# A change to a kernel

A Trainium2 kernel in Tile for eight cores. Each change is traced through the code before it is run; then its result is given, and at the end why.

## The inputs

From the reference program:

~~~python
kernel_name = 'mk_sandwich_d1_jaxref_r4_ea11cb'
~~~

The reference program's inputs, by name, type and shape, before any split over the cores:

~~~text
L0_attn_x: bfloat16 [4, 2048, 256]
L0_attn_weight_qkv: bfloat16 [256, 768]
L0_attn_out_w: bfloat16 [256, 256]
L0_attn_out_b: bfloat16 [256]
L0_ffn_W_r: bfloat16 [256, 256]
L0_ffn_W_k: bfloat16 [256, 256]
L0_ffn_W_v: bfloat16 [256, 256]
L0_ffn_mu_r: bfloat16 [256]
L0_ffn_mu_k: bfloat16 [256]
~~~

## The kernel

This version passes the check below.

~~~python
import numpy as np
import concourse.bass as bass
from concourse import mybir
from concourse.libnrt import PhysicalAddress, get_dma_mask_from_physical, logical_to_physical_core_id
F32 = mybir.dt.float32
BF16 = mybir.dt.bfloat16
I32 = mybir.dt.int32
ACT = mybir.ActivationFunctionType
ALU = mybir.AluOpType
AX = mybir.AxisListType
PE, DVE, POOL, ACTE, SP = (mybir.EngineType.PE, mybir.EngineType.DVE, mybir.EngineType.Pool,
                           mybir.EngineType.Activation, mybir.EngineType.SP)
def input_shard_spec():
    return {"L0_attn_x": (("core_a", "core_b"), "hbm", None)}
def route(arm, target):
    base = arm.logical - arm.logical % 8
    odd = arm.node_id_4 & 1
    src = logical_to_physical_core_id(arm.logical, odd, trn_type="TRN2")
    dst = logical_to_physical_core_id(base + target, odd, trn_type="TRN2")
    return PhysicalAddress.from_phys(dst).pnc, arm.pa.rid, get_dma_mask_from_physical(src, dst)
def engines(mask):
    return bin(mask).count("1")
KEYS = {
    'st16a': 58.9, 'mv16a': 47, 'st10a': 53.2, 'st12a': 61.7, 'st13a': 62.5, 'wT0a': 59, 'wT3a': -99,
    'vo6a': -129.5, 'q0a': -93.8, 'q2a': -130, 'acc1b': 24, 'acc1c': 3, 's24a': 23.5, 'acc2c': -1002.1,
    's29a': 27.5, 's30a': 12.5, 'b0a': -998.8, 'k0a': 22.5, 'k1b': 27, 'k2b': 27, 'r2b': -1004.6, 'v2a': 17.5,
    'y2a': 17.5,
}
class Plan:
    LATENCY = {(PE, PE): 0.0, (DVE, DVE): 0.127, (ACTE, ACTE): 0.153, (POOL, DVE): 0.08, (POOL, POOL): 0.1}
    def __init__(self, slots, free, keys, patience):
        self.keys, self.patience, self.counts = keys, patience, {}
        self.slots = {tag: [None] * n for tag, n in slots.items()}
        self.free = dict(free)
        self.ops, self.writers, self.users, self.tags = [], {}, {}, {}
    def given(self, t, *names):
        for name in names:
            self.writers[name] = [dict(eng=None, end=t)]
    def op(self, eng, dur, key, fn, r=(), w=(), new=None, lag=0.0, other=None):
        o = dict(ways=[(eng, dur, fn)] + ([other] if other else []), key=key, new=new, lag=lag, end=None, n=len(self.ops),
                 deps=[d for name in r for d in self.writers[name]])
        if new:
            self.tags[new[0]] = new[1]
            w = tuple(w) + (new[0],)
        for name in w:
            self.writers.setdefault(name, []).append(o)
        if w:
            name = w[0] if isinstance(w[0], str) else "%s%s" % w[0]
            self.counts[name] = self.counts.get(name, -1) + 1
            o["label"] = name + "abcdefgh"[self.counts[name]]
            o["key"] = self.keys.get(o["label"], key)
        for name in set(r) | set(w):
            if name in self.tags:
                self.users.setdefault(name, []).append(o)
        self.ops.append(o)
    def ready(self, o, eng):
        t = self.free.get(eng, 0.0)
        for d in o["deps"]:
            if d["end"] is None:
                return None
            gap = 0.0 if d["eng"] is None else self.LATENCY.get((d["eng"], eng), 0.2 if d["eng"] == PE else 0.16)
            t = max(t, d["end"] + o["lag"] + gap)
        if o["new"]:
            for d in self.users.get(self.slots[o["new"][1]][0], ()):
                if d["end"] is None:
                    return None
                t = max(t, d["end"] + (0.0 if d["eng"] == eng else 0.16))
        return t
    def emit(self):
        todo, done = self.ops, []
        self.ops = []
        while todo:
            cands = []
            for o in todo:
                ways = [(t + way[1], t, way) for way in o["ways"] for t in (self.ready(o, way[0]),) if t is not None]
                if ways:
                    cands.append(min(ways, key=lambda v: v[:2]) + (o,))
            _, first, way, f = min(cands, key=lambda c: (c[1], c[3]["key"]))
            on_pe, others, margin = self.patience[0]
            limit = first + (on_pe if way[0] == PE else others) * way[1]
            _, start, way, o = min((c for c in cands if c[2][0] == way[0] and
                                    (c[1] <= first or c[1] < limit and c[3]["key"] < f["key"] - margin)),
                                   key=lambda c: (c[3]["key"], c[3]["n"]))
            o["eng"], o["start"], o["end"], o["fn"] = way[0], start, start + way[1], way[2]
            self.free[o["eng"]] = o["end"]
            if o["new"]:
                q = self.slots[o["new"][1]]
                q.pop(0)
                q.append(o["new"][0])
            todo.remove(o)
            done.append(o)
        self.patience = self.patience[1:]
        for o in sorted(done, key=lambda o: o["start"]):
            o["fn"]()
def kernel(tc, ins, outs):
    nc = tc.nc
    x = ins["L0_attn_x"]
    out = outs[0]
    EPS = 1e-5
    ORDER = [4, 5, 6, 7, 0, 1, 2, 3]
    Q_LIMIT = 3.0
    UNIT = 2.0 ** -10
    eps_col = [207.0 / 4096.0]
    eps_col.append(round((256.0 * EPS - eps_col[0] ** 2) ** 0.5 * 2 ** 14) / 2 ** 14)
    with (
        tc.sbuf_pool(name="sb", bufs=1) as sb,
        tc.sbuf_pool(name="wk", bufs=8) as wk,
        tc.sbuf_pool(name="pp", bufs=6) as pp,
        tc.psum_pool(name="ps", bufs=2) as ps,
        tc.psum_pool(name="pm", bufs=4) as pm,
    ):
        xk_o = sb.tile([128, 2, 8, 128], BF16, name="xk_o")
        xk_p = sb.tile([128, 2, 8, 128], BF16, name="xk_p")
        v_o = sb.tile([128, 8, 258], BF16, name="v_o")
        v_p = sb.tile([128, 8, 258], BF16, name="v_p")
        bnd = sb.tile([128, 256], BF16, name="bnd")
        group = {j: 5 if j == 6 else j for j in range(8)}
        recv = {j: sb.tile([128, 8, 2 if j == 5 else 1, 256], BF16, name="recv%d" % j) for j in set(group.values())}
        y_out = {j: sb.tile([128, 2 if j == 5 else 1, 256], BF16, name="y%d" % j) for j in set(group.values())}
        x_sb = sb.tile([128, 8, 256], BF16, name="x_sb")
        wqkv = sb.tile([128, 2, 768], BF16, name="wqkv")
        wo = sb.tile([128, 2, 256], BF16, name="wo")
        wf = sb.tile([128, 3, 2, 256], BF16, name="wf")
        b_t = sb.tile([128, 2, 128], BF16, name="b_t")
        mu_bf = sb.tile([128, 2, 2], BF16, name="mu_bf")
        mu = sb.tile([128, 2, 2], F32, name="mu")
        nu = sb.tile([128, 2, 2], F32, name="nu")
        warm = sb.tile([128, 512], BF16, name="warm")
        ident = sb.tile([128, 128], BF16, name="ident")
        drop = sb.tile([128, 2, 256], BF16, name="drop")
        drop_k = sb.tile([128, 2, 256], BF16, name="drop_k")
        cent = sb.tile([128, 2, 256], BF16, name="cent")
        sign = sb.tile([128, 2], BF16, name="sign")
        mu_bc = sb.tile([128, 2, 2, 128], BF16, name="mu_bc")
        sel = sb.tile([128, 128], BF16, name="sel")
        ones = sb.tile([128, 128], BF16, name="ones")
        mhalf = sb.tile([128, 16], F32, name="mhalf")
        xn = sb.tile([128, 8, 256], BF16, name="xn")
        mv1 = sb.tile([128, 8, 2], F32, name="mv1")
        rs1 = sb.tile([128, 8], F32, name="rs1")
        wT = sb.tile([128, 4, 2, 256], BF16, name="wT")
        G = sb.tile([128, 2, 256], BF16, name="G")
        Wvo = sb.tile([128, 2, 256], BF16, name="Wvo")
        QgT = sb.tile([128, 2, 8, 128], BF16, name="QgT")
        wfT = sb.tile([128, 3, 2, 256], BF16, name="wfT")
        wmix = sb.tile([128, 2, 2, 2, 256], BF16, name="wmix")
        x1 = sb.tile([128, 8, 256], BF16, name="x1")
        xn1T = sb.tile([128, 2, 9, 128], BF16, name="xn1T")
        xr = x[0].rearrange("(p j) c -> p j c", j=8)
        wqkv_d = ins["L0_attn_weight_qkv"].rearrange("(a p) d -> p a d", p=128)
        nc.sync.dma_start(out=x_sb[:, 4:6, :], in_=xr[:, 4:6, :])
        nc.scalar.dma_start(out=wqkv[:, :, 0:512], in_=wqkv_d[:, :, 0:512])
        nc.sync.dma_start(out=x_sb[:, 6:8, :], in_=xr[:, 6:8, :])
        nc.sync.dma_start(out=x_sb[:, 0:4, :], in_=xr[:, 0:4, :])
        nc.scalar.dma_start(out=wqkv[:, :, 512:768], in_=wqkv_d[:, :, 512:768])
        nc.scalar.dma_start(out=wo[:], in_=ins["L0_attn_out_w"].rearrange("(a p) d -> p a d", p=128))
        nc.gpsimd.memset(b_t[:], 0.0)
        nc.gpsimd.memset(mhalf[:], -0.5)
        nc.gpsimd.memset(xn[:, :, 255:256], UNIT)
        nc.gpsimd.memset(v_o[:, :, 256:257], eps_col[0])
        nc.gpsimd.memset(v_o[:, :, 257:258], eps_col[1])
        with nc.allow_non_contiguous_dma(reason="small vectors, one element per partition"):
            nc.sync.dma_start(out=b_t[:, :, 127:128], in_=ins["L0_attn_out_b"].rearrange("(a p o) -> p a o", p=128, o=1))
            nc.sync.dma_start(out=mu_bf[:, 0, :], in_=ins["L0_ffn_mu_r"].rearrange("(a p) -> p a", p=128))
            nc.sync.dma_start(out=mu_bf[:, 1, :], in_=ins["L0_ffn_mu_k"].rearrange("(a p) -> p a", p=128))
        for i, n in enumerate(("L0_ffn_W_r", "L0_ffn_W_k", "L0_ffn_W_v")):
            nc.sync.dma_start(out=wf[:, i], in_=ins[n].rearrange("(a p) d -> p a d", p=128))
        pid = nc.sync.partition_id()
        manual = tc.manual_schedule(engines={PE, DVE, POOL, ACTE, SP})
        manual.__enter__()
        nc.vector.memset(warm[:], 0.0)
        nc.vector.memset(drop[:], 0.0)
        nc.vector.memset(ident[:], 0.0)
        nc.vector.memset(bnd[0:1, :], 0.0)
        nc.vector.memset(cent[:], -1.0 / 256.0)
        nc.vector.memset(ones[:], 1.0)
        nc.vector.memset(sel[:], 0.0)
        def diagonal(ap, n, fill):
            nc.gpsimd.affine_select(out=ap, in_=ap, compare_op=ALU.not_equal, fill=fill, base=0,
                                    pattern=[[-1, n]], channel_multiplier=1)
        diagonal(drop[:, 0, 0:128], 128, 1.0)
        diagonal(drop[:, 1, 128:255], 127, 1.0)
        nc.gpsimd.affine_select(out=drop[:, 1, 0:255], in_=drop[:, 1, 0:255], compare_op=ALU.not_equal, fill=-1.0,
                                base=-127, pattern=[[0, 255]], channel_multiplier=1)
        diagonal(ident[:], 128, 1.0)
        nc.vector.tensor_copy(out=drop_k[:], in_=drop[:])
        nc.vector.memset(drop_k[:, :, 255:256], 1.0 / 16.0)
        def last_row(ap, fill):
            nc.gpsimd.affine_select(out=ap, in_=ap, compare_op=ALU.not_equal, fill=fill, base=-127, pattern=[[0, 1]],
                                    channel_multiplier=1)
        last_row(drop_k[:, 1, 255:256], -255.0 / 16.0)
        nc.gpsimd.memset(sign[:], 1.0)
        last_row(sign[:, 1:2], -1.0 + 2.0 ** -8)
        wps = pm.tile([128, 512], F32, name="warm_ps", tag="m")
        for _ in range(6):
            nc.tensor.matmul(wps[:], lhsT=warm[:, 0:128], rhs=warm[:], start=True, stop=True)
        cc_ctx = tc.collective(replica_groups=[list(range(8))],
                               shared_outs=[xk_p[:], v_p[:], bnd[0:1, :]] + [r[:] for r in recv.values()], sems=10)
        cc = cc_ctx.__enter__()
        s_xk, s_v, s_bnd, *s_out = cc.sems
        def pow_half(dst, var, n):
            nc.gpsimd.tensor_tensor(out=dst, in0=var, in1=mhalf[:, :n], op=ALU.pow)
        plan = Plan({"s": 2, "acc": 2, "m": 4}, {PE: 3.3, DVE: 2.3, ACTE: 3.6, POOL: 3.7},
                    KEYS, [(0.3, 0.0, 0.4), (0.3, 0.0, 5.0)])
        op = plan.op
        T = {}
        for t, names in ((2.38, ("x4", "x5")), (3.32, ("w0", "w1")), (3.65, ("x6", "x7")), (4.1, ("w2",)),
                         (4.86, ("x0", "x1", "x2", "x3")), (5.3, ("w3",)), (5.5, ("b_t",)), (7.0, ("wf",))):
            plan.given(t, *names)
        def psum(name, shape, dtype=F32):
            T[name] = (pm if plan.tags[name] == "m" else ps).tile(shape, dtype, name=name[0] + "_ps", tag=plan.tags[name])
            return T[name]
        def chain(dst, terms, start=True, stop=True):
            for i, (l, r) in enumerate(terms):
                nc.tensor.matmul(dst, lhsT=l, rhs=r, start=(start and i == 0), stop=(stop and i == len(terms) - 1))
        def keys(g, k):
            return (xk_o, v_o, (4, 0)[g] + k) if g < 2 else (xk_p, v_p, (4, 0)[g - 2] + k)
        def scores(i, t, g):
            for k in range(4):
                xk, _, kt = keys(g, k)
                chain(T["s", i][:, k, :], [(xk[:, c, kt, :], QgT[:, c, t, :]) for c in range(2)])
        def qk(i, t, g):
            psum(("s", i), [128, 4, 128])
            scores(i, t, g)
        def evacuate(key, dst, name, scale=1.0, eng=None, w=(), dve_time=0.598):
            def on_act():
                nc.scalar.activation(out=dst, in_=T[name][:], func=ACT.Copy, scale=scale)
            def on_dve():
                nc.vector.tensor_scalar(dst, T[name][:], scale, None, ALU.mult)
            act, dve = (ACTE, 0.478, on_act), (DVE, dve_time, on_dve)
            op(*(dve if eng == DVE else act)[:2], key, (dve if eng == DVE else act)[2], r=[name], w=w,
               other=dve if eng is None else None)
        def stats1(p0, key):
            def bn(p):
                T["st1", p] = wk.tile([128, 6], F32, name="st1")
                nc.vector.bn_stats(out=T["st1", p][:], in_=x_sb[:, p, :])
            def ve():
                T["ve1", p0] = wk.tile([128, 2], F32, name="ve1")
                nc.vector.tensor_scalar(T["ve1", p0][:], mv1[:, p0:p0 + 2, 1], EPS, None, ALU.add)
            for p in (p0, p0 + 1):
                op(DVE, 0.335, key, lambda p=p: bn(p), r=["x%d" % p], w=[("st1", p)])
            for p in (p0, p0 + 1):
                op(DVE, 0.075, key - 30, lambda p=p: nc.vector.bn_aggr(out=mv1[:, p, :], in_=T["st1", p][:]), r=[("st1", p)],
                   w=[("mv1", p0)])
            op(DVE, 0.07, key - 30, ve, r=[("mv1", p0)], w=[("ve1", p0)])
            op(POOL, 0.664, key, lambda: pow_half(rs1[:, p0:p0 + 2], T["ve1", p0][:], 2), r=[("ve1", p0)], w=[("rs1", p0)])
            for p in (p0, p0 + 1):
                op(DVE, 0.256, key, lambda p=p: nc.vector.tensor_scalar(xn[:, p, 0:255], x_sb[:, p, 0:255], mv1[:, p, 0:1],
                                                                        rs1[:, p:p + 1], ALU.subtract, ALU.mult),
                   r=[("rs1", p0)], w=[("xn", p0)])
        def xT(p0, key):
            def transposes():
                pt = psum(("xt", p0), [128, 2, 2, 128], BF16)
                for p in range(2):
                    for c in range(2):
                        nc.tensor.transpose(out=pt[:, c, p, :], in_=xn[:, p0 + p, c * 128:(c + 1) * 128], identity=ident[:])
            op(PE, 0.264, key, transposes, r=[("xn", p0)], new=(("xt", p0), "m"))
            evacuate(key, xk_o[:, :, p0:p0 + 2, :], ("xt", p0), w=[("xk", p0), "xk"], dve_time=0.331)
        def weight_T(i, src, rhs, tag, key, r):
            def mm():
                pt = psum(("wT", i), [128, 2, 256])
                for k in range(2):
                    chain(pt[:, k, :], [(src[:, a, k * 128:(k + 1) * 128], rhs[:, a, :]) for a in range(2)])
            op(PE, (0.85, 0.85, 0.43, 0.43)[i], key, mm, r=r, new=(("wT", i), tag))
            evacuate(key, wT[:, i], ("wT", i), eng=ACTE if i < 2 else None, w=[("w", i)])
        def contract_d(dst, name, i0, i1, scale, bias, key, r=()):
            def mm():
                pt = psum((name, 0), [128, 2, 256])
                for a in range(2):
                    chain(pt[:, a, :], [(wT[:, i0, d, a * 128:(a + 1) * 128], wT[:, i1, d, :]) for d in range(2)],
                          stop=not (bias and a == 1))
                if bias:
                    chain(pt[:, 1, :], [(b_t[:, e, :], cent[:, e, :]) for e in range(2)], start=False)
            op(PE, 0.43 + 0.27 * bias, key, mm, r=[("w", i0), ("w", i1)] + list(r), new=((name, 0), "m"))
            evacuate(key, dst[:], (name, 0), scale, w=[name])
        def qg(p0, key):
            def mm():
                qp = psum(("q", p0), [128, 2, 2, 128])
                for c2 in range(2):
                    chain(qp[:, c2], [(G[:, c1, c2 * 128:(c2 + 1) * 128], xk_o[:, c1, p0:p0 + 2, :]) for c1 in range(2)])
            op(PE, 0.524, key, mm, r=[("xk", p0), "G"], new=(("q", p0), "m"))
            evacuate(key, QgT[:, :, p0:p0 + 2, :], ("q", p0), w=[("Q", p0)])
        def guard(p0, key, eng, e, dur):
            def square():
                T["sq1", p0] = wk.tile([128, 2, 2, 128], BF16, name="q_sq")
                eng.tensor_tensor(out=T["sq1", p0][:], in0=QgT[:, :, p0:p0 + 2, :], in1=QgT[:, :, p0:p0 + 2, :], op=ALU.mult)
            def norm():
                n_ps = psum(("n", 0), [128, 8]) if first else T["n", 0]
                for t in range(2):
                    chain(n_ps[:, p0 + t:p0 + t + 1], [(T["sq1", p0][:, c, t, :], sign[:, c:c + 1]) for c in range(2)])
            first = p0 == 4
            op(e, dur, key, square, r=[("Q", p0)], w=[("sq1", p0)])
            if first:
                op(PE, 0.09, key, norm, r=[("sq1", p0)], new=(("n", 0), "acc"))
            else:
                op(PE, 0.09, key, norm, r=[("sq1", p0), ("n", 0)], w=[("n", 0)])
        def vproj(p0, tag, key, eng=None):
            def mm():
                vp = psum(("vo", p0), [128, 2, 256])
                for p in range(2):
                    chain(vp[:, p, :], [(xk_o[:, c, p0 + p, :], Wvo[:, c, :]) for c in range(2)])
            op(PE, 0.524, key, mm, r=[("xk", p0), "Wvo"], new=(("vo", p0), tag))
            evacuate(key, v_o[:, p0:p0 + 2, 0:256], ("vo", p0), eng=eng, w=["v"])
        def exchange(dst, src, sem):
            for arm in tc.SwitchCoreId([POOL], n=512):
                pnc, rid, mask = route(arm, arm.logical % 8 ^ 1)
                cc.remote_dma(dst, src, remote_sem=sem, pid=pnc, routing_id=rid, dma_engine_mask=mask)
                cc.wait_inc(sem, engines(mask), acquire=[dst])
        def wf_T(i):
            def mm():
                pt = psum(("wf", i), [128, 2, 256], BF16)
                for a in range(2):
                    for k in range(2):
                        nc.tensor.transpose(out=pt[:, k, a * 128:(a + 1) * 128], in_=wf[:, i, a, k * 128:(k + 1) * 128],
                                            identity=ident[:])
            op(PE, 0.264, 1.5 + i, mm, r=["wf"], new=(("wf", i), "m"))
            evacuate(1.5 + i, wfT[:, i], ("wf", i), w=["wfT%d" % i], dve_time=0.331)
        def centre():
            for a in range(2):
                diagonal(cent[:, a, a * 128:(a + 1) * 128], 128, 255.0 / 256.0)
        def scale_bias():
            nc.gpsimd.tensor_scalar(b_t[:, :, 127], b_t[:, :, 127], 1.0 / UNIT, 0.0, ALU.mult, ALU.add)
        def worst():
            T["n_max"] = sb.tile([128, 1], F32, name="n_max")
            nc.vector.tensor_reduce(out=T["n_max"][:], in_=T["n", 0][:], axis=AX.X, op=ALU.max)
        def compare():
            T["over"] = sb.tile([128, 1], BF16, name="over")
            nc.vector.tensor_scalar(T["over"][:], T["n_max"][:], Q_LIMIT, None, ALU.is_gt)
        def count():
            chain(psum(("o", 0), [128, 1])[0:1, :], [(T["over"][:], ones[:, 0:1])])
        flag = sb.tile([1, 1], I32, name="flag")
        op(POOL, 0.48, -98, centre, w=["cent"])
        op(POOL, 0.16, -90, scale_bias, r=["b_t"], w=["b_t"])
        for i, p0 in enumerate((4, 6, 0, 2)):
            stats1(p0, -100 + i)
            xT(p0, -50 + i)
        weight_T(0, wqkv[:, :, 0:256], drop, "s", -60, ["w0"])
        weight_T(1, wqkv[:, :, 256:512], drop_k, "s", -60, ["w1"])
        contract_d(G, "G", 0, 1, 1.0 / 16.0, False, -55)
        weight_T(2, wqkv[:, :, 512:768], drop, "acc", 45, ["w2"])
        weight_T(3, wo, cent, "acc", 46, ["w3", "cent"])
        contract_d(Wvo, "Wvo", 2, 3, 1.0, True, 47, r=["b_t"])
        for i, p0 in enumerate((4, 6, 0, 2)):
            qg(p0, -45 + i)
            guard(p0, i, nc.vector, DVE, 0.335)
            vproj(p0, "m", 60 + i)
        op(POOL, 0.4, -50, lambda: exchange(xk_p[:], xk_o[:], s_xk), r=["xk"])
        op(POOL, 0.4, 9, lambda: exchange(v_p[:], v_o[:], s_v), r=["v"])
        op(DVE, 0.075, -40, worst, r=[("n", 0)], w=["n_max"])
        op(DVE, 0.07, -40, compare, r=["n_max"], w=["over"])
        op(PE, 0.05, -40, count, r=["over"], new=(("o", 0), "acc"))
        op(DVE, 0.065, -40, lambda: nc.vector.tensor_copy(out=flag[:], in_=T["o", 0][0:1, :]), r=[("o", 0)], w=["flag"])
        for i in range(2):
            op(PE, 0.53, 70 + i, lambda i=i: qk(i, 4, i), r=["xk", ("Q", 4)], new=(("s", i), "s"))
        plan.emit()
        taken = max(plan.writers["flag"][-1]["end"] + 0.82, plan.free[PE] + 0.3)
        plan.free.update({e: max(plan.free[e], taken + (0.15 if e == ACTE else 0.0)) for e in (PE, DVE, ACTE)})
        unsafe = nc.values_load(flag[0:1, 0:1], engines=[PE, DVE], min_val=0, max_val=128,
                                skip_runtime_bounds_check_because="a count of at most 128 partitions")
        with tc.If(unsafe > 0):
            for t in range(8):
                mx = wk.tile([128, 4], F32, name="mx")
                for g in range(4):
                    s_ps = ps.tile([128, 4, 128], F32, name="f_ps", tag="acc")
                    xk = (xk_o, xk_p)[g // 2]
                    for c in range(2):
                        nc.tensor.matmul(s_ps[:], lhsT=QgT[:, c, t, :], rhs=xk[:, c, 4 * (g % 2):4 * (g % 2) + 4, :],
                                         start=(c == 0), stop=(c == 1))
                    nc.vector.tensor_reduce(out=mx[:, g:g + 1], in_=s_ps[:], axis=AX.XY, op=ALU.max)
                m1 = wk.tile([128, 1], F32, name="m1")
                nc.vector.tensor_reduce(out=m1[:], in_=mx[:], axis=AX.X, op=ALU.max)
                nc.vector.tensor_scalar(sel[:, 127:128], m1[:], -1.0 / UNIT, None, ALU.mult)
                m_ps = ps.tile([128, 128], F32, name="m_ps", tag="acc")
                nc.tensor.matmul(m_ps[:], lhsT=sel[:], rhs=ident[:], start=True, stop=True)
                nc.vector.tensor_tensor(out=QgT[:, 1, t, :], in0=QgT[:, 1, t, :], in1=m_ps[:], op=ALU.add)
            for i in range(2):
                scores(i, 4, i)
        of = out.rearrange("b s c -> (b s) c").rearrange("(r p j) c -> p r j c", r=8, p=128, j=8)
        LAST, FOLDED, LATE = -1000.0, (1, 2), 80.0
        def small(name):
            T[name] = wk.tile([128, 1], F32, name=name[0])
            return T[name]
        def work(name, shape):
            T[name] = wk.tile(shape, BF16, name=name[0])
            return T[name]
        def attention(i, t, g):
            def exp():
                T["p", i] = pp.tile([128, 4, 128], BF16, name="pT")
                nc.scalar.activation(out=T["p", i][:], in_=T["s", i][:], func=ACT.Exp)
            def pv():
                acc = psum(("acc", t), [128, 512]) if g == 0 else T["acc", t]
                for k in range(4):
                    _, v, kt = keys(g, k)
                    nc.tensor.matmul(acc[:, 0:258], lhsT=T["p", i][:, k, :], rhs=v[:, kt, 0:258],
                                     start=(g == 0 and k == 0), stop=(g == 3 and k == 3))
            if i > 1:
                op(PE, 0.53, i - 2.1, lambda: qk(i, t, g), new=(("s", i), "s"))
            op(ACTE, 0.478, i, exp, r=[("s", i)], w=[("p", i)])
            if g == 0:
                op(PE, 0.53, i, pv, r=[("p", i)], new=(("acc", t), "acc"))
            else:
                op(PE, 0.53, i, pv, r=[("p", i), ("acc", t)], w=[("acc", t)])
        def exchange_boundary():
            xn1 = T["xn1", 7]
            for arm in tc.SwitchCoreId([POOL], n=512):
                rank = arm.logical % 8
                if rank % 2 == 0:
                    pnc, rid, mask = route(arm, rank ^ 1)
                    cc.remote_dma(bnd[0:1, :], xn1[127:128, :], remote_sem=s_bnd, pid=pnc, routing_id=rid,
                                  dma_engine_mask=1)
                else:
                    cc.wait_inc(s_bnd, 1, acquire=[bnd[0:1, :]])
        def send(j0, n, sem, key):
            def transfer():
                for arm in tc.SwitchCoreId([POOL], n=512):
                    rank = arm.logical % 8
                    if rank:
                        pnc, rid, mask = route(arm, 0)
                        cc.remote_dma(recv[j0][:, rank], y_out[j0][:], remote_sem=sem, pid=pnc,
                                      routing_id=rid, dma_engine_mask=mask)
                    else:
                        base = arm.logical - rank
                        odd = arm.node_id_4 & 1
                        ph = [logical_to_physical_core_id(base + r, odd, trn_type="TRN2") for r in range(8)]
                        total = sum(engines(get_dma_mask_from_physical(ph[r], ph[0])) for r in range(1, 8))
                        cc.wait_inc(sem, total, acquire=[recv[j0][:]])
            def own():
                queue.dma_start(out=of[:, 0, j0:j0 + n, :], in_=y_out[j0][:])
            def others():
                nc.sync.dma_start(out=of[:, 1:8, j0:j0 + n, :], in_=recv[j0][:, 1:8], cond=(pid == 0))
            ys = [("y", j) for j in range(j0, j0 + n)]
            op(POOL, 0.4, key, transfer, r=ys, w=[("sent", j0)])
            queue = nc.scalar if j0 in (2, 3, 4) else nc.sync
            op(ACTE if j0 in (2, 3, 4) else SP, 0.1 if j0 in (2, 3, 4) else 0.4, LATE if j0 in (2, 3, 4) else 0, own, r=ys)
            op(SP, 0.4, 0, others, r=[("sent", j0)], w=[("stored", j0)], lag=2.6)
        def post(t, e):
            last = t == 3
            k = LAST if last else e
            def acc():
                return T["acc", t][:, 0:256]
            op(ACTE, 0.357, k, lambda: nc.scalar.activation(out=work(("sq", t), [128, 258])[:], in_=T["acc", t][:, 0:258],
                                                            func=ACT.Square, scale=1.0 / 16.0, accum_out=small(("v2", t))[:]),
               r=[("acc", t)], w=[("v2", t)])
            op(POOL, 0.505, k, lambda: pow_half(small(("rs", t))[:], T["v2", t][:], 1), r=[("v2", t)], w=[("rs", t)])
            if last:
                def covariance():
                    nc.vector.scalar_tensor_tensor(out=work(("xu", t), [128, 256])[:], in0=T["xc", t][:], scalar=1.0,
                                                   in1=acc(), op0=ALU.mult, op1=ALU.mult, accum_out=small(("c2", t))[:])
                op(DVE, 0.256, 3, lambda: nc.vector.tensor_scalar(work(("xc", t), [128, 256])[:], x_sb[:, t, :], mv1[:, t, 0:1],
                                                                  2.0 / 256.0, ALU.subtract, ALU.mult), w=[("xc", t)])
                op(DVE, 0.07, 3, lambda: nc.vector.tensor_scalar(small(("vx", t))[:], mv1[:, t, 1:2], 1.0 + EPS, None, ALU.add),
                   w=[("vx", t)])
                op(DVE, 0.335, k, covariance, r=[("v2", t), ("acc", t), ("xc", t)], w=[("c2", t)])
                op(DVE, 0.13, k + 1, lambda: nc.vector.tensor_scalar(small(("el", t))[:], T["acc", t][:, 256:257],
                                                                 T["acc", t][:, 256:257], -EPS / eps_col[0] ** 2, ALU.mult,
                                                                 ALU.mult), r=[("v2", t), ("acc", t)], w=[("el", t)])
                op(DVE, 0.13, k, lambda: nc.vector.scalar_tensor_tensor(out=small(("q", t))[:], in0=T["rs", t][:],
                                                                        scalar=T["el", t][:], in1=T["c2", t][:],
                                                                        op0=ALU.mult, op1=ALU.add),
                   r=[("rs", t), ("el", t), ("c2", t)], w=[("q", t)])
                op(DVE, 0.13, k, lambda: nc.vector.scalar_tensor_tensor(out=small(("ve", t))[:], in0=T["q", t][:],
                                                                        scalar=T["rs", t][:], in1=T["vx", t][:],
                                                                        op0=ALU.mult, op1=ALU.add),
                   r=[("rs", t), ("q", t), ("vx", t)], w=[("ve", t)])
            op(DVE, 0.396, k + 40 * last, lambda: nc.vector.scalar_tensor_tensor(out=x1[:, t, :], in0=acc(), scalar=T["rs", t][:],
                                                                     in1=x_sb[:, t, :], op0=ALU.mult, op1=ALU.add),
               r=[("acc", t), ("rs", t)], w=[("x1", t)])
            if not last:
                statistics("a", t, k, lambda: x1[:, t, :], ("x1", t), EPS)
            op(POOL, 0.505, k, lambda: pow_half(small(("rs3", t))[:], T["ve", t][:], 1), r=[("ve", t)], w=[("rs3", t)])
            op(DVE, 0.256, k, lambda: nc.vector.tensor_scalar(work(("xn1", t), [128, 256])[:], x1[:, t, :],
                                                              mv1[:, t, 0:1] if last else T["mva", t][:, 0:1],
                                                              T["rs3", t][:], ALU.subtract, ALU.mult),
               r=[("x1", t), ("rs3", t)], w=[("xn1", t)])
            if t == 7:
                op(POOL, 0.4, k, exchange_boundary, r=[("xn1", t)], w=["bnd"])
            def transposes():
                pt = psum(("xT", t), [128, 2, 128], BF16)
                for c in range(2):
                    nc.tensor.transpose(out=pt[:, c, :], in_=T["xn1", t][:, c * 128:(c + 1) * 128], identity=ident[:])
            op(PE, 0.132, k, transposes, r=[("xn1", t)], new=(("xT", t), "m"))
            op(ACTE, 0.264, k, lambda: nc.scalar.copy(out=xn1T[:, :, t + 1, :], in_=T["xT", t][:]),
               r=[("xT", t)], w=[("xn1T", t + 1)],
               other=(DVE, 0.2, lambda: nc.vector.tensor_copy(out=xn1T[:, :, t + 1, :], in_=T["xT", t][:])) if t < 4 else None)
            if t == 7:
                op(ACTE, 0.264, k + 2, lambda: nc.scalar.copy(out=xn1T[:, :, 0, 1:128], in_=T["xT", t][:, :, 0:127]),
                   r=[("xT", t)], w=[("xn1T", 0)])
        def statistics(tag, t, k, src, name, eps):
            def aggr():
                T["mv" + tag, t] = wk.tile([128, 2], F32, name="mv" + tag)
                nc.vector.bn_aggr(out=T["mv" + tag, t][:], in_=T["st" + tag, t][:])
            def stats():
                T["st" + tag, t] = wk.tile([128, 6], F32, name="st" + tag)
                nc.vector.bn_stats(out=T["st" + tag, t][:], in_=src())
            ve = "ve" if tag == "a" else "vf"
            op(DVE, 0.335, k, stats, r=[name], w=[("st" + tag, t)])
            op(DVE, 0.075, min(k, LAST + 1) if t < 5 else k, aggr, r=[("st" + tag, t)], w=[("mv" + tag, t)])
            op(DVE, 0.07, min(k, LAST + 1) if t < 5 else k, lambda: nc.vector.tensor_scalar(small((ve, t))[:], T["mv" + tag, t][:, 1:2], eps, None, ALU.add),
               r=[("mv" + tag, t)], w=[(ve, t)])
        def boundary_column():
            def column():
                bp = psum(("b", 0), [128, 2])
                for c in range(2):
                    nc.tensor.matmul(bp[:, c:c + 1], lhsT=bnd[0:1, c * 128:(c + 1) * 128], rhs=ones[0:1, 0:1],
                                     start=True, stop=True)
            op(PE, 0.13, 25, column, r=["bnd"], new=(("b", 0), "m"), lag=4.0)
            op(ACTE, 0.06, 25, lambda: nc.scalar.copy(out=xn1T[:, :, 0, 0:1], in_=T["b", 0][:].unsqueeze(2)),
               r=[("b", 0)], w=[("xn1T", 0)])
        def gate(t, k):
            last = t in (3, 4)
            def v():
                vp = psum(("v", t), [128, 256])
                chain(vp[:], [(T["ka", t][:, c, :], wfT[:, 2, c, :]) for c in range(2)])
            op(PE, 0.263, k, v, r=[("ka", t), "wfT2"], new=(("v", t), "m"))
            op(DVE, 0.335, k, lambda: nc.vector.scalar_tensor_tensor(out=work(("z", t), [128, 256])[:], in0=T["th", t][:],
                                                                     scalar=1.0, in1=T["v", t][:], op0=ALU.add, op1=ALU.mult),
               r=[("th", t), ("v", t)], w=[("z", t)])
            statistics("f", t, k, lambda: T["z", t][:], ("z", t), 4 * EPS)
            op(POOL, 0.505, k, lambda: pow_half(small(("rs4", t))[:], T["vf", t][:], 1), r=[("vf", t)], w=[("rs4", t)])
            if last:
                op(DVE, 0.196, k + 10, lambda: nc.vector.tensor_scalar(work(("zc", t), [128, 256])[:], T["z", t][:],
                                                                       T["mvf", t][:, 0:1], None, ALU.subtract),
                   r=[("z", t), ("mvf", t)], w=[("zc", t)])
                op(DVE, 0.396, k, lambda: nc.vector.scalar_tensor_tensor(out=y_out[group[t]][:, t - group[t], :], in0=T["zc", t][:],
                                                                         scalar=T["rs4", t][:], in1=x1[:, t, :],
                                                                         op0=ALU.mult, op1=ALU.add),
                   r=[("zc", t), ("rs4", t), ("x1", t)], w=[("y", t)])
                return
            if t < 3:
                k = LAST + (45, 2, 3)[t]
            def normalized(eng):
                return lambda: eng.tensor_scalar(work(("yn", t), [128, 256])[:], T["z", t][:], T["mvf", t][:, 0:1],
                                                 T["rs4", t][:], ALU.subtract, ALU.mult)
            op(DVE, 0.256, k, normalized(nc.vector), r=[("z", t), ("rs4", t)], w=[("yn", t)])
            def residual(eng):
                return lambda: eng.tensor_tensor(out=y_out[group[t]][:, t - group[t], :], in0=T["yn", t][:], in1=x1[:, t, :], op=ALU.add)
            if t < 3:
                op(DVE, 0.202, k, residual(nc.vector), r=[("yn", t), ("x1", t)], w=[("y", t)],
                   other=(POOL, 0.623, residual(nc.gpsimd)))
            else:
                op(POOL, 0.623, k, residual(nc.gpsimd), r=[("yn", t), ("x1", t)], w=[("y", t)])
        def relu_square(t, k):
            def relu(eng):
                dst, src = work(("kr", t), [128, 2, 128]), T["k", t]
                if eng == DVE:
                    nc.vector.tensor_scalar(dst[:], src[:], 0.0, None, ALU.max)
                else:
                    nc.scalar.activation(out=dst[:], in_=src[:], func=ACT.Relu)
            def square(eng):
                dst, src = work(("ka", t), [128, 2, 128]), T["kr", t]
                if eng == DVE:
                    nc.vector.tensor_tensor(out=dst[:], in0=src[:], in1=src[:], op=ALU.mult)
                else:
                    nc.scalar.activation(out=dst[:], in_=src[:], func=ACT.Square)
            either = t in (1, 2, 3, 4)
            op(ACTE, 0.264, k, lambda: relu(ACTE), r=[("k", t)], w=[("kr", t)],
               other=(DVE, 0.331, lambda: relu(DVE)) if either else None)
            op(ACTE, 0.307, k, lambda: square(ACTE), r=[("kr", t)], w=[("ka", t)],
               other=(DVE, 0.202, lambda: square(DVE)) if either else None)
        def tanh(t, k, src=None):
            op(ACTE, 0.264, k, lambda: nc.scalar.activation(out=work(("th", t), [128, 256])[:], in_=T["r", t][:], func=ACT.Tanh,
                                                            scale=0.5), r=[src or ("r", t)], w=[("th", t)])
        def ffn(t, k):
            xp, xc = xn1T[:, :, t, :], xn1T[:, :, t + 1, :]
            xs = [("xn1T", t), ("xn1T", t + 1)]
            def both(ap):
                return ap.unsqueeze(1).to_broadcast([128, 2, 2, 128])
            if t in FOLDED:
                def kmm(w):
                    kp = psum(("k", t), [128, 2, 128]) if w else T["k", t]
                    for e in range(2):
                        chain(kp[:, e, :], [(wmix[:, 1, w, c, e * 128:(e + 1) * 128], (xc, xp)[w][:, c, :]) for c in range(2)],
                              start=(w == 1 and e == 0), stop=(w == 0 and e == 1))
                def rmm(w):
                    rp = psum(("r", t), [128, 256]) if w else T["r", t]
                    chain(rp[:], [((xc, xp)[w][:, c, :], wmix[:, 0, w, c, :]) for c in range(2)], start=w == 1, stop=w == 0)
                op(PE, 0.263, k - 2, lambda: kmm(1), r=[xs[0], "wmix1"], new=(("k", t), "m"))
                op(PE, 0.263, k - 2, lambda: rmm(1), r=[xs[0], "wmix0"], new=(("r", t), "m"))
                op(PE, 0.263, k, lambda: kmm(0), r=[xs[1], ("k", t)], w=[("k", t)])
                op(PE, 0.263, k, lambda: rmm(0), r=[xs[1], ("r", t)], w=[("r", t)])
            else:
                op(DVE, 0.202, k, lambda: nc.vector.tensor_tensor(out=work(("d", t), [128, 2, 128])[:], in0=xc, in1=xp,
                                                                  op=ALU.subtract), r=xs, w=[("d", t)])
                op(DVE, 0.335, k, lambda: nc.vector.tensor_tensor(out=work(("part", t), [128, 2, 2, 128])[:],
                                                                  in0=both(T["d", t][:]), in1=mu_bc[:], op=ALU.mult),
                   r=[("d", t), "mu_bc"], w=[("part", t)])
                op(DVE, 0.335, k, lambda: nc.vector.tensor_tensor(out=work(("mix", t), [128, 2, 2, 128])[:],
                                                                  in0=T["part", t][:], in1=both(xp), op=ALU.add),
                   r=[("part", t)] + xs, w=[("mix", t)])
                def kmm():
                    kp = psum(("k", t), [128, 2, 128])
                    for e in range(2):
                        chain(kp[:, e, :], [(wfT[:, 1, c, e * 128:(e + 1) * 128], T["mix", t][:, 1, c, :]) for c in range(2)])
                def rmm():
                    chain(psum(("r", t), [128, 256])[:], [(T["mix", t][:, 0, c, :], wfT[:, 0, c, :]) for c in range(2)])
                op(PE, 0.263, k, kmm, r=[("mix", t), "wfT1"], new=(("k", t), "m"))
                op(PE, 0.263, k, rmm, r=[("mix", t), "wfT0"], new=(("r", t), "m"))
            relu_square(t, k)
            tanh(t, k)
            gate(t, k)
        def last_ffn():
            xs = {j: xn1T[:, :, j + 1, :] for j in (2, 3, 4)}
            early = {3: (2, 1), 4: (4, 0)}
            late = {3: (3, 0), 4: (3, 1)}
            def k_part(t, half, first):
                kp = psum(("k", t), [128, 2, 128]) if first else T["k", t]
                j, w = half[t]
                for e in range(2):
                    chain(kp[:, e, :], [(wmix[:, 1, w, c, e * 128:(e + 1) * 128], xs[j][:, c, :]) for c in range(2)],
                          start=(first and e == 0), stop=(not first and e == 1))
            def r_part(t, half, first):
                if first and t == 4:
                    psum(("r", 43), [128, 2, 256])
                T["r", t] = rp = T["r", 43][:, 4 - t, :]
                j, w = half[t]
                chain(rp, [(xs[j][:, c, :], wmix[:, 0, w, c, :]) for c in range(2)],
                      start=(first and t == 4), stop=(not first and t == 3))
            for t, k in ((4, 35), (3, 37)):
                op(PE, 0.263, k, lambda t=t: k_part(t, early, True), r=[("xn1T", early[t][0] + 1), "wmix1"], new=(("k", t), "s"))
            op(PE, 0.263, 37, lambda: r_part(4, early, True), r=[("xn1T", 5), "wmix0"], new=(("r", 43), "acc"))
            op(PE, 0.263, 37, lambda: r_part(3, early, True), r=[("xn1T", 3), ("r", 43)], w=[("r", 43)])
            for t in (4, 3):
                op(PE, 0.263, LAST, lambda t=t: k_part(t, late, False), r=[("xn1T", 4), ("k", t)], w=[("k", t)])
            for t in (4, 3):
                op(PE, 0.263, LAST + 1, lambda t=t: r_part(t, late, False), r=[("xn1T", 4), ("r", 43)], w=[("r", 43)])
            relu_square(4, LAST)
            relu_square(3, LAST)
            for t in (4, 3):
                tanh(t, LAST + 1, ("r", 43))
            gate(4, LAST)
            gate(3, LAST + 1)
        def prepare_ffn():
            for i in range(3):
                wf_T(i)
            op(POOL, 0.1, 0, lambda: nc.gpsimd.tensor_copy(out=mu[:], in_=mu_bf[:]), w=["mu"])
            op(POOL, 0.1, 0, lambda: nc.gpsimd.tensor_scalar(nu[:], mu[:], -1.0, 1.0, ALU.mult, ALU.add), r=["mu"], w=["nu"])
            op(POOL, 0.6, 0, lambda: nc.gpsimd.tensor_copy(out=mu_bc[:], in_=mu_bf[:].unsqueeze(3).to_broadcast([128, 2, 2, 128])),
               w=["mu_bc"])
            for m in range(2):
                for w, f in ((0, mu), (1, nu)):
                    for c in range(2):
                        op(POOL, 0.5, 3 + 4 * c, lambda m=m, w=w, f=f, c=c: nc.gpsimd.tensor_scalar(
                            wmix[:, m, w, c, :], wfT[:, m, c, :], f[:, m, c:c + 1], 0.0, ALU.mult, ALU.add),
                           r=["mu", "nu", "wfT%d" % m], w=["wmix%d" % m])
        steps = [(4, 0), (4, 1), (5, 0), (5, 1), (4, 2), (4, 3), (5, 2), (5, 3)]
        steps += [(t, g) for t in ORDER[2:] for g in range(4)]
        prepare_ffn()
        for i, (t, g) in enumerate(steps):
            attention(i, t, g)
        end = {t: steps.index((t, 3)) for t in ORDER}
        for t in ORDER:
            post(t, end[t])
            if t == 7:
                boundary_column()
        sends = {6: (5, 2), 7: (7, 1), 0: (0, 1), 1: (1, 1), 2: (2, 1)}
        for i, t in enumerate((5, 6, 7, 0, 1, 2)):
            k = end[t] + 2 if t > 4 else {0: 26, 1: 34, 2: 36}[t]
            ffn(t, k)
            if t in sends:
                send(*sends[t], s_out[i - 1], k)
        last_ffn()
        send(4, 1, s_out[5], LAST + 2)
        send(3, 1, s_out[6], LAST + 2)
        plan.emit()
        manual.__exit__(None, None, None)
        cc_ctx.__exit__(None, None, None)
~~~

## The check

Each version is built for the chip and then run in the instruction-level simulator with its race detector on. The run must end, and the outputs must be finite and agree with the reference within bounds. A version can fail by a data race, a semaphore race, a deadlock, NaN or inf, wrong values, a read of memory that it has not written, or a refusal by the build. The simulator fills memory that was never written with NaN and refuses most reads of bytes that still belong to an earlier tile. Tile gives a tile its slot at its first write; tiles of one tag take their slots in the order in which the code first writes them, while other ready work may be reordered; a deadlock over slots is found when the kernel is built.

## Change 1, to the kernel above

~~~diff
--- before.py
+++ after.py
@@ -195,9 +195,9 @@
         for _ in range(6):
             nc.tensor.matmul(wps[:], lhsT=warm[:, 0:128], rhs=warm[:], start=True, stop=True)
         cc_ctx = tc.collective(replica_groups=[list(range(8))],
-                               shared_outs=[xk_p[:], v_p[:], bnd[0:1, :]] + [r[:] for r in recv.values()], sems=10)
+                               shared_outs=[xk_p[:], v_p[:], bnd[0:1, :]] + [r[:] for r in recv.values()], sems=11)
         cc = cc_ctx.__enter__()
-        s_xk, s_v, s_bnd, *s_out = cc.sems
+        s_xk, s_v, s_bnd, s_done, *s_out = cc.sems
         def pow_half(dst, var, n):
             nc.gpsimd.tensor_tensor(out=dst, in0=var, in1=mhalf[:, :n], op=ALU.pow)
         plan = Plan({"s": 2, "acc": 2, "m": 4}, {PE: 3.3, DVE: 2.3, ACTE: 3.6, POOL: 3.7},
@@ -417,7 +417,10 @@
                     if rank:
                         pnc, rid, mask = route(arm, 0)
                         cc.remote_dma(recv[j0][:, rank], y_out[j0][:], remote_sem=sem, pid=pnc,
-                                      routing_id=rid, dma_engine_mask=mask)
+                                      routing_id=rid, dma_engine_mask=mask, local_sem=s_done)
+                        if j0 == 3:
+                            cc.wait_inc(s_done, len(s_out) * engines(mask), acquire_for_writing=[y[:] for y in y_out.values()],
+                                        block_collective=True)
                     else:
                         base = arm.logical - rank
                         odd = arm.node_id_4 & 1
~~~

### Trace

1. Hunks.
 - `sems=10` becomes `sems=11`.
 - The unpack gains `s_done` between `s_bnd` and `*s_out`.
 - In `send.transfer`, ranks 1 to 7 add `local_sem=s_done` to each `remote_dma`. The arm with `j0 == 3` also waits on `s_done` for `len(s_out) * engines(mask)`, with `acquire_for_writing` over every `y_out` tile and `block_collective=True`.
 - No tile, tag, PSUM bank or shape changes.

2. Does the unpack still give enough send semaphores? Before, 10 - 3 = 7; now 11 - 4 = 7. In the loop, i = 1..5 uses `s_out[0]` to `s_out[4]`; the last two calls use `s_out[5]` and `s_out[6]`. Indices 0..6 are all present, and `s_xk`, `s_v`, `s_bnd` keep their positions. One more semaphore is small against the 256 on the core, of which some are reserved.

3. How many increments reach `s_done` on a sender? The sends are (5,2), (7,1), (0,1), (1,1), (2,1), (4,1), (3,1). The loop's first item, t = 5, is not a key of `sends`; 5 and 6 leave in one transfer. That is seven transfers, each one `remote_dma` per rank. `mask` depends on the arm and target 0 only, so it is equal in all seven. With e = `engines(mask)`, the receiver already counts e per sender in `total`. Counting the local side likewise, the sum is 7e, exactly the wait value.

4. Can 7e be met by a mixture before all transfers finish? The Trainium skill's DMA page warns that in-flight DMAs sharing a semaphore can fill an intermediate threshold with each other's increments. Here the only wait is for the whole sum, which no proper subset reaches. No clear or second wait on `s_done` is printed, and rank 0's arm neither increments nor waits on it.

5. Does the wait come after all seven issues on Pool? If `send(3)` were emitted ahead of another send, Pool would stand at the wait while that issue sat behind it: a hang. `Plan.emit` ends with `for o in sorted(done, key=lambda o: o["start"])`, so planned start decides. Sends 5, 7, 0 and 1 depend on tiles earlier in `ORDER`. The close rivals are `send(4)` and `send(2)`.

6. `send(4)` against `send(3)`: both have key -998. `gate(4, LAST)` precedes `gate(3, LAST + 1)`, and both final residuals run on DVE for 0.396, y4 with the smaller key. y4 is therefore expected first; a tie on key falls to `n`, where `send(4)` is earlier. This order is favourable.

7. `send(2)` against `send(3)`: `send(2)` has key 36, so it loses if both are ready together. `KEYS` sets `'v2a'` and `'y2a'` to 17.5, below tile 3's priority, so y2 may slip. Against that, `end[2]` is 27 and `end[3]` is 31, four steps later. Tile 3 then passes through square, pow, covariance, x1, pow, xn1, transposes, the k products, relu, square, v, z, statistics, pow and y, with latencies between links. DVE and Pool idle in those gaps, and y2 may run on either. Pool patience for others is 0.0, so an idle Pool takes `send(2)` once y2 exists.

8. Trip at the tail: after `rs4` of tile 3, Pool has a gap of DVE latency plus 0.396 before y3. If y2 is done by then, `send(2)` fits there or earlier; only a y2 as late as y4 would lose. The full timetable cannot be run by hand, so this remains the open risk.

9. Does the acquire conflict with readers of y? `own` reads each `y_out` by DMA on ACT or SP, and the sends read it remotely. The remote reads end with `s_done` at 7e. Tile orders accesses to tiles by recorded history, so local stores fall before or after the acquire; a store after it waits for completions that do not depend on that store. No later write to `y_out` exists.

10. Other cores: rank 0 waits on its own `s_out[6]`, filled by the senders' DMAs, which are issued before `s_done` is awaited. No cross-core cycle forms. How the builder treats `block_collective` is not shown.

11. Weighing: the counts match and the shared semaphore has one full-sum wait. The riskiest new item is the `j0 == 3` wait, closed if the `sorted(done, ...)` order puts `send(3)` last, as tile 3's longer, later chain suggests. A pass is forecast; a hang is the alternative.

Verdict before the run: it passes the check (chance of passing: 70 in 100).

### Result

The version passed the check.

## Why change 1 passed

A near version deadlocked:

~~~text
concourse.bass_interp.DeadlockException: Deadlock detected!
 Core 3 deadlocked waiting for Sem97 (barrier_Pool_Activation_PE_DVE_SP_release), sem=0 is_ge 1 in instruction I-18654
 Core 3 deadlocked waiting for Sem97 (barrier_Pool_Activation_PE_DVE_SP_release), sem=0 is_ge 1 in instruction I-18656
~~~

From that version to this one:

~~~diff
--- before.py
+++ after.py
@@ -411,5 +411,4 @@
                 else:
                     cc.wait_inc(s_bnd, 1, acquire=[bnd[0:1, :]])
-        issued = {}
         def send(j0, n, sem, key):
             def transfer():
@@ -420,7 +419,6 @@
                         cc.remote_dma(recv[j0][:, rank], y_out[j0][:], remote_sem=sem, pid=pnc,
                                       routing_id=rid, dma_engine_mask=mask, local_sem=s_done)
-                        issued[rank] = issued.get(rank, 0) + engines(mask)
                         if j0 == 3:
-                            cc.wait_inc(s_done, issued[rank], acquire_for_writing=[y[:] for y in y_out.values()],
+                            cc.wait_inc(s_done, len(s_out) * engines(mask), acquire_for_writing=[y[:] for y in y_out.values()],
                                         block_collective=True)
                     else:
~~~

The easiest place to break is the count of `cc.wait_inc(s_done, len(s_out) * engines(mask), ...)`. With `block_collective=True` it runs as a Pool wait, so a count the core cannot reach stops Pool for good.

On one core only one arm of `tc.SwitchCoreId([POOL], n=512)` runs per transfer. On each of ranks 1 to 7 the seven `send` calls therefore give seven `remote_dma`, each adding e = `engines(mask)` to `s_done`: 7e. `len(s_out)` is 11 - 4 = 7, so the wait asks for 7e.

The near version counted while Python traced the arms: `issued[rank] = issued.get(rank, 0) + engines(mask)`, with `rank = arm.logical % 8`. The 512 arms hold 64 of each rank. If each has e engines and the `j0 == 3` transfer is written last, the first arm of a rank asks for 6 × 64e + e = 385e, and the last for 448e, against 7e.

The message shows Core 3 stopped on `barrier_Pool_Activation_PE_DVE_SP_release` at 0. It does not name `s_done`; likely Pool stood at that wait and the barrier was never released. The differing lines change only this count.

The deciding rule, that Python traces every arm while a core executes one, comes from the code.

On a chip. No chip run of this version is shown, and a pass in the simulator leaves that open.

The trace in hindsight. Step 3 decided it: one `remote_dma` per rank and transfer, seven transfers, 7e. One clause is false: step 9 says that a store after the acquire waits for completions. `acquire_for_writing` holds back later writes only, and the stores in `own` read `y_out`, so the acquire does not delay them; the step's conclusion stands. Step 3's "Counting the local side likewise" was a guess, since no printed line gives the local increment; the pass supports it, as a smaller sum would hang. Steps 5 to 8 left open whether `send(2)` or `send(4)` could be emitted behind the blocking wait. The pass settles that no such hang occurs in the built program; the emission order itself is not printed. Step 10 rested on the unseen treatment of `block_collective`: it is a Pool wait that also holds this collective's later sends, signals and waits.

To carry over. When a wait's count is accumulated in Python inside `SwitchCoreId` arms, check that it counts only the increments one core executes, since the loop body is traced for every arm. For a blocking wait, check also that every counted send is emitted before it.
